# Two attention layers with adapters, then a routed feed-forward stage

A Trainium2 kernel in raw Bass, and a series of changes to it. Each change is traced through the code, then its result is given.

Five engine programs run side by side and are ordered by semaphores alone. The first attention layer steps through slots b from -2 to 8: the tensor engine projects, scores and transposes in shared PSUM banks, Vector masks eight chunks of four heads per item, Scalar exponentiates them, and GpSimd normalizes them and adds the dense bias into the two-slot `xb`. The second layer walks 64 items (8 groups by 8 batch rows) and prepares items one and two ahead, with cache rows loaded into `ck` and `cv` and two of four probability heads rearranged through DRAM. Its first items are started from inside the last slots of the first layer. The feed-forward stage follows on the accumulated rows in `hacc`.

## The inputs

The reference program's inputs, by name, type and shape:

~~~text
x: float32 [8, 128, 512]
itok_B_1_7: int32 [8]
itok_Bx16_0_63: int32 [8, 16]
itok_B_207_1644: int32 [8]
L0_cond_weight: float32 [512, 512]
L0_cond_bias: float32 [512]
L0_cond_lora_a_weights: float32 [8, 16, 512]
L0_cond_lora_b_weights: float32 [8, 512, 16]
L0_cond_scaling_factors: float32 [8]
L0_attn_w_qkv: float32 [768, 512]
L0_attn_b_qkv: float32 [768]
L0_attn_w_dense: float32 [512, 512]
L0_attn_b_dense: float32 [512]
L0_cond2_Wq: float32 [4096, 512]
L0_cond2_Wk: float32 [1024, 512]
L0_cond2_Wv: float32 [1024, 512]
L0_cond2_Wo: float32 [512, 4096]
L0_cond2_q_norm_w: float32 [128]
L0_cond2_k_norm_w: float32 [128]
L0_cond2_k_cache: float32 [64, 32, 8, 128]
L0_cond2_v_cache: float32 [64, 32, 8, 128]
L0_ffn_W: float32 [512, 512]
L0_ffn_b: float32 [512]
L0_ffn_A: float32 [64, 512]
L0_ffn_B: float32 [512, 64]
L0_ffn_gate_w: float32 [4, 512]
L0_ffn_gate_b: float32 [4]
~~~

## The kernel

This version passes the check below. Parts that the changes do not touch are left out, as marked.

~~~python
from contextlib import ExitStack
import numpy as np
import concourse.bass as bass
from concourse import mybir
ALU = mybir.AluOpType
ACT = mybir.ActivationFunctionType
AX = mybir.AxisListType
F32 = mybir.dt.float32
F32R = mybir.dt.float32r
BF16 = mybir.dt.bfloat16
I32 = mybir.dt.int32
P = 128
B, S, D = 8, 128, 512
KT = D // P
H1, G1, D1 = 32, 8, 16
R1 = 16
C1 = 8
QKV1 = (H1 + 2 * G1) * D1
G, REP, HD = 8, 4, 128
PAGES, PSIZE, NPP = 64, 32, 16
L = PSIZE * NPP
LT = L // P
NT = LT + 1
QKV2 = (REP + 2) * HD
SCALE2 = 1.0 / float(np.sqrt(HD))
EPS = 1e-6
EARLY = 12
TAIL = 8
ITEM = 4
LAST = B - 1
BY_DMA = (0, 1)
BY_PE = (2, 3)
QUAD = 32
MASKED = -1e30
TWO_PI = (6.28125, 0.0019350051879882812, 3.019916050e-07)
RANKS = (8, 16, 32, 64)
MAXR, NR = 64, 4
W3 = D + NR + MAXR
def wait(eng, sem, value):
    if isinstance(value, int) and value <= 0:
        return
    eng.wait_ge(sem, value)
def hold(eng):
    eng.nop(nofuse=True)
def wide(ap, n):
    return ap.unsqueeze(2).broadcast_to([ap.shape[0], ap.shape[1], n])
def over(ap, n):
    return ap.unsqueeze(1).broadcast_to([ap.shape[0], n, ap.shape[1]])
# ... lines 49 to 51 left out
def phase1(nc, ctx, t, x1t_h, x1t_l, ident, consts, raw, raw_in, x1_dram, kv_dram, pages, gathered, ps):
    with ExitStack() as memory:
        sb = lambda n, s, d=F32: memory.enter_context(nc.sbuf_tensor("a_" + n, s, d))
        sem = lambda n: ctx.enter_context(nc.semaphore("a_" + n))
        SC, PT, M0, M1, M2 = (0, 1, 2, 3), 4, 5, 6, 7
        ROWS = 32
        NQK = H1 + G1
# ... lines 59 to 85 left out
        vz = sb("vz", [P, 2, G1, 2, D1])
        cxt = sb("cxt", [P, KT, P])
        wd = sb("wd", [P, KT, D])
        b_dense = sb("b_dense", [P, D])
        causal = sb("causal", [P, P])
        blocks = sb("blocks", [P, 2])
        xin = sb("xin", [P, D])
        xb = sb("xb", [P, 2, D])
        x1 = sb("x1", [P, 2, D])
        mn = sb("mn", [P, H1])
        rs = sb("rs", [P, H1])
        ri = sb("ri", [P, H1])
        scrap = sb("scrap", [P, 2 * D1])
        la_in, lb_in, b_cond_in, kv_in = sem("la_in"), sem("lb_in"), sem("b_cond_in"), sem("kv_in")
        wc_in = [sem(f"wc_in{o}") for o in range(KT)]
        qkv_in, rest_in, ids_in = sem("qkv_in"), sem("rest_in"), sem("ids_in")
        adapters_in, id_sb, chosen_sb = sem("adapters_in"), sem("id_sb"), sem("chosen_sb")
        xt_in, xin_in = sem("xt_in"), sem("xin_in")
        low_ps, low_sb, yt_ps, yt_sb = sem("low_ps"), sem("low_sb"), sem("yt_ps"), sem("yt_sb")
        q_ps, kv_ps, qkv_sb = sem("q_ps"), sem("kv_ps"), sem("qkv_sb")
        rope_ab, rope_done, v_sb = sem("rope_ab"), sem("rope_done"), sem("v_sb")
        rope_first = sem("rope_first")
        qt_ps, kt_ps, qt_sb, bd_sb = sem("qt_ps"), sem("kt_ps"), sem("qt_sb"), sem("bd_sb")
        sc_ps, masked, exp_done = sem("sc_ps"), sem("masked"), sem("exp_done")
        pt_ps, pv_done = sem("pt_ps"), sem("pv_done")
        pt_sb = [sem("pt_sb_dve"), sem("pt_sb_act")]
        ri_sb, pn_sb, cxt_sb, zero_sb = sem("ri_sb"), sem("pn_sb"), sem("cxt_sb"), sem("zero_sb")
        de_ps, xb_sb, x1_sb, x1_out = sem("de_ps"), sem("xb_sb"), sem("x1_sb"), sem("x1_out")
        xt_ps, xh_sb, xl_sb = sem("xt_ps"), sem("xh_sb"), sem("xl_sb")
        def slots(slot):
            for b in range(-2, B + 1):
                slot(b)
        def inside(b):
            return 0 <= b < B
        def context_bank(b):
            return M2 if inside(b + 2) else M0
        choice = ((adapters, "adapters"), (ls, "ls"), (which, "which"))
        qkv_small = ((b_qkv, "b_qkv"), (cos, "cos"), (sin, "sin"), (ident, "ident"))
        QKV_LOADS = 1 + len(qkv_small)
        rest = ((blocks, "blocks"), (causal, "causal"), (wd, "wd"), (b_dense, "b_dense"))
        def run_sync(sp, ahead):
            def load(b):
                wait(sp, yt_ps, b)
                sp.dma_start(xt[:], t["xt"][:, :, bass.ds(b, 1), :].rearrange("p k b s -> p k (b s)")).then_inc(xt_in, 16)
            def load_in(b):
                wait(sp, xb_sb, b)
                sp.dma_start(xin[:], t["x"][bass.ds(b, 1)].rearrange("b s d -> (b s) d")).then_inc(xin_in, 16)
            def store(b):
                sp.wait_ge(x1_sb, b + 1)
                sp.dma_start(x1_dram[bass.ds(b, 1)].rearrange("b s d -> (b s) d"), x1[:, b % 2]).then_inc(x1_out, 16)
            cache_rows, first_out_weights = ahead
            load(0)
            sp.dma_start(la[:], t["la"]).then_inc(la_in, 16)
            sp.dma_start(lb[:], t["lb"]).then_inc(lb_in, 16)
            for o in range(KT):
                cols = slice(o * P, (o + 1) * P)
                sp.dma_start(wc[:, :, cols], t["wc"][:, :, cols]).then_inc(wc_in[o], 16)
            sp.dma_start(b_cond[:], t["b_cond"]).then_inc(b_cond_in, 16)
            sp.dma_start(wq[:, :, 0:D], t["wq"][:, :, 0:D]).then_inc(qkv_in, 16)
            for dst, name in qkv_small:
                sp.dma_start(dst[:], t[name]).then_inc(qkv_in, 16)
            sp.dma_start(wq[:, :, D:], t["wq"][:, :, D:]).then_inc(kv_in, 16)
            load_key_row(sp)
            for dst, name in rest:
                sp.dma_start(dst[:], t[name]).then_inc(rest_in, 16)
            for c in range(KT):
                sp.dma_start(raw[:, c], t["w2"][0, c]).then_inc(raw_in[c], 16)
            sp.wait_ge(ids_in, 16)
            def slot(b):
                if inside(b - 2):
                    store(b - 2)
                if inside(b):
                    load_in(b)
                if b == LAST:
                    sp.wait_ge(gathered, 16 * EARLY * B)
                    cache_rows(Item(0, 0))
                if b == LAST + 1:
                    cache_rows(Item(0, 1))
                    first_out_weights()
                if inside(b + 2) and b > -2:
                    load(b + 2)
                if -2 < b < LAST:
                    for n in range((b + 1) * EARLY, (b + 2) * EARLY):
                        gather(sp, t, pages, kv_dram, gathered, n)
                if b >= LAST:
                    first = EARLY * B + TAIL * (b - LAST)
                    for n in range(first, first + TAIL):
                        gather(sp, t, pages, kv_dram, gathered, n)
            slots(slot)
            store(B - 1)
        def run_tensor(pe, ahead):
            def low_rank(a):
                if a == 0:
# ... lines 179 to 197 left out
            def project_q(a):
# ... lines 199 to 202 left out
                for k in range(KT):
                    mm = pe.matmul(ps[:, M2, :], yt[:, k], wq[:, k, 0:D], start=k == 0, stop=k == KT - 1)
                mm.then_inc(q_ps, 1)
            def project_kv(a):
                if a == 0:
# ... lines 208 to 212 left out
            def turn_k(a):
                pe.wait_ge(rope_done, a + 1)
                wait(pe, cxt_sb, a - 1)
                flat = kr[:].rearrange("p g j d -> p (g j d)")
                for k in range(KT):
# ... lines 218 to 224 left out
            def scores(b, half):
                if half == 0:
                    pe.wait_ge(qt_sb, b + 1)
                    pe.wait_ge(bd_sb, b + 1)
                wait(pe, masked, 8 * b + 4 * half)
                for k in (2 * half, 2 * half + 1):
                    cols = slice(k % 2 * 2 * P, (k % 2 + 1) * 2 * P)
                    for r in range(4):
# ... lines 233 to 235 left out
                        if k % 2 == 1:
                            mm.then_inc(sc_ps, 1)
            def turn_probs(b, c):
                pe.wait_ge(pn_sb, 8 * b + c + 1)
                wait(pe, pt_sb[(c + 1) % 2], 4 * b + (c + 1) // 2)
                for j in range(4):
# ... lines 242 to 260 left out
            def dense(d):
                if d == 0:
                    pe.wait_ge(rest_in, 16 * len(rest))
                pe.wait_ge(cxt_sb, d + 1)
                if inside(d + 2):
                    pe.wait_ge(low_sb, d + 3)
# ... lines 267 to 276 left out
            def slot(b):
                if inside(b - 1):
                    turn_probs(b - 1, 6)
                if b == LAST + 1:
                    pe.wait_ge(masked, 8 * B)
                    next_scores(Item(0, 0), 0)
                if inside(b + 1):
# ... lines 284 to 332 left out
        def run_scalar(act, ahead):
            def low_out(a):
# ... lines 335 to 337 left out
                wait(act, yt_ps, a)
                act.activation(low[:], ps[:, M0, 0:P], ACT.Copy, scale=chosen[:, a:a + 1]).then_inc(low_sb, 1)
            def y_out(a):
                if a == 0:
                    act.wait_ge(b_cond_in, 16)
                act.wait_ge(yt_ps, a + 1)
                wait(act, kv_ps, a)
                wait(act, q_ps, a)
                for o in range(KT):
                    op = act.activation(yt[:, o], ps[:, M1, o * P:(o + 1) * P], ACT.Identity, bias=b_cond[:, o:o + 1])
                op.then_inc(yt_sb, 1)
            def qt_out(a):
                act.wait_ge(qt_ps, a + 1)
                wait(act, sc_ps, 8 * a)
                act.activation(qt[:].rearrange("p k s -> p (k s)"), ps[:, M1, :], ACT.Copy).then_inc(qt_sb, 1)
            def exponent(b, c):
                act.wait_ge(masked, 8 * b + c + 1)
                wait(act, pt_ps, 8 * b + c - 3)
                for j in range(4):
                    h = 4 * c + j
                    op = act.activation(pr[:, c % 4, j], sm[:, c % 2, j], ACT.Exp, bias=mn[:, h:h + 1],
                                        scale=-1.0, accum_out=rs[:, h:h + 1])
                op.then_inc(exp_done, 1)
            def probs_out(b, c):
                act.wait_ge(pt_ps, 8 * b + c + 1)
                wait(act, pv_done, b - 1)
                act.activation(pt[:, b % 2, c].rearrange("p j s -> p (j s)"), ps[:, PT, :], ACT.Copy).then_inc(pt_sb[1], 1)
            def context_out(d):
                act.wait_ge(pv_done, d + 1)
                wait(act, de_ps, d)
                act.activation(cxt[:].rearrange("p k s -> p (k s)"), ps[:, context_bank(d), :], ACT.Copy).then_inc(cxt_sb, 1)
            def x1_high(d):
                act.wait_ge(xt_ps, d + 1)
# ... lines 371 to 432 left out
            for dst, name in choice:
                act.dma_start(dst[:], t[name]).then_inc(adapters_in, 16)
            act.wait_ge(zero_sb, 1)
            act.activation(scrap[:], vz[:, 0, 0], ACT.Copy)
            act.dma_start(pages[:], t["pages"]).then_inc(ids_in, 16)
            load_tables(act)
            slots(slot)
        def run_vector(dve, ahead):
            def choose_adapters():
                dve.wait_ge(adapters_in, 16 * len(choice))
                dve.tensor_copy(adapter_f[:], adapters[:]).then_inc(id_sb, 1)
                dve.wait_ge(id_sb, 1)
                dve.tensor_scalar(chosen[:], adapter_f[:], which[:, 0:1], ls[:, 0:1], ALU.is_equal, ALU.mult).then_inc(chosen_sb, 1)
            def kv_out(a):
                dve.wait_ge(kv_ps, a + 1)
                wait(dve, rope_ab, a)
                wait(dve, v_sb, a)
                dve.tensor_tensor(qkv[:, D:], ps[:, M1, 0:QKV1 - D], b_qkv[:, D:], ALU.add).then_inc(qkv_sb, 1)
            def q_out(a):
                if a == 0:
                    dve.wait_ge(qkv_in, 16 * QKV_LOADS)
                dve.wait_ge(q_ps, a + 1)
                wait(dve, rope_ab, a)
                wait(dve, v_sb, a)
                dve.tensor_tensor(qkv[:, 0:D], ps[:, M2, :], b_qkv[:, 0:D], ALU.add).then_inc(qkv_sb, 1)
            def rope_of_first():
                dve.wait_ge(qkv_sb, 2)
                qk = qkv[:, 0:NQK * D1].rearrange("p (h d) -> p h d", d=D1)
                half = D1 // 2
                dve.tensor_tensor(rope_a[:], qk, over(cos[:], NQK), ALU.mult)
                dve.tensor_tensor(rope_b[:, :, 0:half], qk[:, :, half:], over(sin[:, 0:half], NQK), ALU.mult).then_inc(rope_first, 1)
            def rope_sum(a):
                if a == 0:
                    dve.wait_ge(rope_first, 1)
                dve.wait_ge(rope_ab, a + 1)
                wait(dve, kt_ps, a)
# ... lines 469 to 472 left out
                dve.tensor_tensor(kr[:], rope_a[:, H1:].unsqueeze(2).broadcast_to(shape),
                                  rope_b[:, H1:].unsqueeze(2).broadcast_to(shape), ALU.add).then_inc(rope_done, 1)
            def keys_out(a):
                if a == 0:
                    dve.wait_ge(rest_in, 16 * len(rest))
                dve.wait_ge(kt_ps, a + 1)
                wait(dve, sc_ps, 8 * a)
                for j in range(2):
                    op = dve.tensor_scalar(bd[:, :, j], ps[:, M2, :].rearrange("p (k s) -> p k s", s=P), blocks[:, j:j + 1], None, ALU.mult)
                op.then_inc(bd_sb, 1)
            def mask(b, c):
                dve.wait_ge(sc_ps, 8 * b + c + 1)
                wait(dve, exp_done, 8 * b + c - 1)
                hold(dve)
                for j in range(4):
                    h = 4 * c + j
                    op = dve.tensor_tensor_reduce(sm[:, c % 2, j], ps[:, SC[c % 4], j * P:(j + 1) * P], causal[:], -1.0 / D1, -MASKED,
                                                  ALU.add, ALU.min, mn[:, h:h + 1])
                op.then_inc(masked, 1)
            def probs_out(b, c):
                dve.wait_ge(pt_ps, 8 * b + c + 1)
                wait(dve, pv_done, b - 1)
                dve.tensor_copy(pt[:, b % 2, c].rearrange("p j s -> p (j s)"), ps[:, PT, :]).then_inc(pt_sb[0], 1)
            def invert(b, c):
                dve.wait_ge(exp_done, 8 * b + c + 1)
                heads = slice(4 * c, 4 * c + 4)
                dve.reciprocal(ri[:, heads], rs[:, heads]).then_inc(ri_sb, 1)
            def residual(d):
                dve.wait_ge(de_ps, d + 1)
                dve.wait_ge(xb_sb, d + 1)
                wait(dve, xt_ps, d - 1)
                wait(dve, x1_out, 16 * (d - 1))
                dve.tensor_tensor(x1[:, d % 2], ps[:, M0, :], xb[:, d % 2], ALU.add).then_inc(x1_sb, 1)
            def x1_rest(d):
                dve.wait_ge(xh_sb, d + 1)
                dve.tensor_tensor(x1t_l[:, bass.ds(d, 1)].rearrange("p b k s -> p (b k s)"), ps[:, M0, :],
                                  x1t_h[:, bass.ds(d, 1)].rearrange("p b k s -> p (b k s)"), ALU.subtract).then_inc(xl_sb, 1)
            next_products, next_values, next_queries, next_keys, next_minima, next_low_weights, next_low_kv_weights = ahead
            def slot(b):
                if inside(b):
                    mask(b, 2)
                    mask(b, 3)
                    invert(b, 0)
                if b == 1:
                    table_cosines(dve)
                if b in (2, 3):
                    table_products(dve, b - 2)
# ... lines 520 to 545 left out
                    mask(b, 6)
                    probs_out(b, 2)
                    invert(b, 4)
                if inside(b + 1):
                    rope_sum(b + 1)
                if inside(b):
                    mask(b, 7)
                    invert(b, 5)
                if b == LAST + 1:
                    next_minima(Item(0, 0), 0)
                if b == LAST + 1:
                    next_products(Item(0, 1))
                if inside(b - 1):
                    residual(b - 1)
                if b == LAST:
                    next_values(Item(0, 0))
                if inside(b + 1):
                    keys_out(b + 1)
                if b == -1:
# ... lines 565 to 584 left out
        def run_gpsimd(pool, ahead):
            def rope(a):
# ... lines 587 to 590 left out
                if a > 0:
                    pool.tensor_tensor(rope_a[:], qk, over(cos[:], NQK), ALU.mult)
                    pool.tensor_tensor(rope_b[:, :, 0:half], qk[:, :, half:], over(sin[:, 0:half], NQK), ALU.mult)
                pool.tensor_tensor(rope_b[:, :, half:], qk[:, :, 0:half], over(sin[:, half:], NQK), ALU.mult).then_inc(rope_ab, 1)
            def values(a):
                pool.wait_ge(qkv_sb, 2 * (a + 1))
# ... lines 597 to 602 left out
            def normalize(b, c):
                pool.wait_ge(ri_sb, 8 * b + c + 1)
                pool.tensor_tensor(pr[:, c % 4], pr[:, c % 4], wide(ri[:, 4 * c:4 * c + 4], P), ALU.mult).then_inc(pn_sb, 1)
            def with_bias(b):
                if b == 0:
                    pool.wait_ge(rest_in, 16 * len(rest))
                pool.wait_ge(xin_in, 16 * (b + 1))
                wait(pool, x1_sb, b - 1)
                pool.tensor_tensor(xb[:, b % 2], xin[:], b_dense[:], ALU.add).then_inc(xb_sb, 1)
            next_q_weights, next_kv_weights, next_queries, next_rms, next_keys, next_cache_keys, next_cache_values = ahead
            def slot(b):
                if inside(b - 1):
                    normalize(b - 1, 6)
                    normalize(b - 1, 7)
                if inside(b):
                    values(b)
                    normalize(b, 0)
                    normalize(b, 1)
                    normalize(b, 2)
                if inside(b + 1):
                    rope(b + 1)
                if inside(b):
                    normalize(b, 3)
                if b == LAST - 1:
                    next_q_weights(0, range(0, 1))
                if inside(b):
                    with_bias(b)
                if b == LAST:
                    next_queries(Item(0, 0))
                if b == LAST - 1:
                    next_q_weights(0, range(1, 2))
                if inside(b):
                    normalize(b, 4)
                    normalize(b, 5)
                if b == LAST:
                    next_rms(Item(0, 0))
                    next_keys(Item(0, 0))
                if b == LAST:
                    next_cache_keys(Item(0, 0))
                if b == LAST + 1:
                    next_cache_values(Item(0, 0))
                if b == LAST + 1:
                    next_queries(Item(0, 1))
            pool.memset(vz[:], 0.0).then_inc(zero_sb, 1)
            pool.wait_ge(zero_sb, 1)
            pool.wait_ge(qkv_in, 16 * QKV_LOADS)
            slots(slot)
    return (run_sync, run_tensor, run_scalar, run_vector, run_gpsimd), (xl_sb, x1_out)
def tables(nc, ctx, memory, t, consts):
    mask_row, cw, sw = consts
    sb = lambda n, s, d=F32: memory.enter_context(nc.sbuf_tensor("t_" + n, s, d))
    sem = lambda n: ctx.enter_context(nc.semaphore("t_" + n))
# ... lines 655 to 672 left out
    def load_key_row(sp):
        sp.dma_start(key_row[:], t["key_row"]).then_inc(key_row_in, 16)
# ... lines 675 to 706 left out
    def table_sines(act):
        act.wait_ge(step, 9)
        act.activation(sine[:], angle[:], ACT.Sin).then_inc(sines, 1)
        act.activation(half_sine[:], angle[:], ACT.Sin, scale=0.5).then_inc(sines, 1)
    return load_tables, load_key_row, table_angles, table_masks, table_cosines, table_products, table_sines
def phase2_consts(nc, ctx):
    sb = lambda n, s, d: ctx.enter_context(nc.sbuf_tensor(n, s, d))
    return (sb("mask_row", [P, B, NT * P], BF16),
            sb("cw", [P, B, 2, HD], F32), sb("sw", [P, B, 2, HD], F32))
class Item:
    def __init__(self, g, b):
        self.g, self.b = (g, b) if b < B else (g + 1, b - B)
        self.n = self.g * B + self.b
    def ahead(self, k):
        return Item(self.g, self.b + k)
    def before(self):
# ... lines 723 to 725 left out
    def exists(self):
        return not (isinstance(self.g, int) and self.g >= G)
def phase3(nc, ctx, t, ident, w_h, w_l, x1t_l, cw, sw, raw, hacc, x1_dram, out, ps, x1_out,
           k_ps, qab_sb, kab_sb, wql_sb, wkvl_sb, qtl_sb, knl_sb, mn_sb, pl_sb, h_sb):
    sb = lambda n, s, d=F32: ctx.enter_context(nc.sbuf_tensor("c_" + n, s, d))
    sem = lambda n: ctx.enter_context(nc.semaphore("c_" + n))
    NX = NR + MAXR
    DONE = G * B
    CUT = W3 // 2
    F, GL = (0, 2, 4), (7, 1, 5, 3, 1, 5, 3, 1)
# ... lines 736 to 740 left out
    HT, LT = 6, 7
    def free(tile, b):
        return tile[:, b].rearrange("p k s -> p (k s)")
# ... lines 744 to 764 left out
    def flat(ap):
        return ap.rearrange("p a b -> p (a b)")
# ... lines 767 to 769 left out
    def load(sp):
        sp.wait_ge(wql_sb, KT * (G + 1))
        sp.wait_ge(wkvl_sb, G + 1)
        sp.dma_start(bt, t["bt"]).then_inc(weights_in, 16)
        sp.dma_start(b_ffn, t["b_ffn"]).then_inc(weights_in, 16)
        sp.wait_ge(qab_sb, DONE)
        sp.wait_ge(kab_sb, DONE)
        sp.wait_ge(x1_out, 16 * B)
        for b in range(B):
            sp.dma_start(x1[b], x1_dram[b]).then_inc(x1_in, 16)
# ... lines 780 to 799 left out
    def gate(pe, b):
# ... lines 801 to 810 left out
        product(pe, b, second_of(b), slice(CUT, W3), True).then_inc(gl_ps, 1)
    def rest(pe, b):
        if b == 0:
            pe.wait_ge(mn_sb, REP * DONE)
# ... lines 815 to 862 left out
    def choose(dve, b):
# ... lines 864 to 866 left out
        dve.wait_ge(gl_ps, b + 1)
        dve.tensor_tensor(sc[:, k], gate_of(b)[:, 0:NR], b_gate[:], ALU.add).then_inc(sc_sb, 1)
        dve.wait_ge(sc_sb, b + 1)
        dve.tensor_reduce(top[:, k:k + 1], sc[:, k], AX.X, ALU.max).then_inc(top_sb, 1)
        dve.wait_ge(top_sb, b + 1)
        dve.scalar_tensor_tensor(out=weight[:, k], in0=sc[:, k], scalar=top[:, k:k + 1], in1=first[:],
                                 op0=ALU.is_ge, op1=ALU.mult).then_inc(weight_sb, 1)
        dve.wait_ge(weight_sb, b + 1)
        dve.tensor_reduce(expert[:, k:k + 1], weight[:, k], AX.X, ALU.max).then_inc(expert_sb, 1)
        dve.wait_ge(expert_sb, b + 1)
        wait(dve, lowt_ps, b - 1)
# ... lines 878 to 888 left out
    def finish(dve, b):
        dve.wait_ge(done_ps, b + 1)
        dve.tensor_tensor(hacc[:, b], rows_of(b), hacc[:, b], ALU.add).then_inc(y_sb, 1)
    def rows_dve(dve):
        add_second(dve, 0)
# ... lines 894 to 902 left out
    def prepare(pool):
# ... lines 904 to 906 left out
        for b in range(B):
            pool.wait_ge(ht_ps, b + 1)
            pool.tensor_tensor(hacc[:, b], x1[b], b_ffn, ALU.add).then_inc(xb_sb, 1)
    return ((load_small, load, store), (turn, gate, rest, low_rank, batches), (h_out, split_b, rows_act),
            (h_rest, choose, rows_dve), prepare)
def phase2(nc, t, x1t_h, x1t_l, ident, consts, raw, raw_in, half, kv_dram, x1_dram, out, pages, gathered, ps, first_stage):
    mask_row, cw, sw = consts
    with ExitStack() as ctx:
        sb = lambda n, s, d=F32: ctx.enter_context(nc.sbuf_tensor("b_" + n, s, d))
        sem = lambda n: ctx.enter_context(nc.semaphore("b_" + n))
        (sync_first, tensor_first, scalar_first, vector_first, gpsimd_first), (xl_sb, x1_out) = first_stage
        SC, PT, OT, SM, PJQ, PJK = 0, 2, 4, 5, 6, 7
        OUT = (SM, OT, OT, SM)
        NK = NT * P
        CUT = NK // 2
        LEAD = 512 - CUT
# ... lines 923 to 963 left out
        def slots(eng, slot):
            def head(g):
                for b in range(B):
                    m = Item(g, b)
                    one, two = m.ahead(1), m.ahead(2)
                    slot(m, one if one.exists() else None, two if two.exists() else None, m.before())
            for g in range(G):
                head(g)
        def swapped(ap, h):
            return ap.rearrange("p (h t d) -> p h t d", h=h, t=2)[:, :, ::-1, :]
        def halves(ap, h):
            return ap.rearrange("p h (t d) -> p h t d", t=2)
        def kv_width(g):
            return W3 - D if isinstance(g, int) and g == G else QKV2 - D
# ... lines 978 to 981 left out
        blocks_dram = nc.dram_tensor("blocks_of_probs", [len(BY_DMA), P, NK], F32).ap()
        def by_quadrant(ap):
            return ap.rearrange("p (c t j) -> p c t j", c=LT, j=QUAD)
        def by_tile(ap):
            return ap.rearrange("p (t c j) -> p c t j", c=LT, j=QUAD)
# ... lines 987 to 990 left out
        def _(sp):
            def chunk(g, c):
                if c < KT:
                    wait(sp, wol_sb, KT * (g - 1) + c + 1)
                else:
                    wait(sp, wql_sb, KT * (g + 1))
                    wait(sp, wkvl_sb, g + 1)
                if isinstance(g, int) and g == G:
                    src = t["w3"][c:c + 1]
                else:
                    src = t["w2"][bass.ds(g, 1), c] if c < KT else t["wo2"][bass.ds(g, 1), c - KT]
                sp.dma_start(raw[:, c % KT, 0:src.shape[-1]], src.rearrange("g p n -> (g p) n")).then_inc(raw_in[c % KT], 16)
            def key_rows(m):
                wait(sp, kcl_sb, m.n)
                keys = kv_dram[m.b, m.g, :, 0:HD * PSIZE].rearrange("j (d s) -> d j s", d=HD)
                sp.dma_start(ck[:].rearrange("p (j s) -> p j s", s=PSIZE), keys).then_inc(ck_in, 16)
            def value_rows(m):
                wait(sp, vcl_sb, m.n)
                for q in range(LT):
                    rows_of = kv_dram[m.b, m.g, :, HD * PSIZE:].rearrange("(t q) (s d) -> q s t d", q=LT, d=HD)[q]
                    sp.dma_start(cv[q * PSIZE:(q + 1) * PSIZE], rows_of).then_inc(cv_in, 16)
            def blocks_away(m, h):
                d = BY_DMA.index(h)
                sp.wait_ge(blk_sb, len(BY_DMA) * m.n + d + 1)
                wait(sp, moved_in[d], 16 * LT * m.n)
                sp.dma_start(blocks_dram[d], blk[:, d]).then_inc(blk_out[d], 16)
            def blocks_back(m, h):
                d = BY_DMA.index(h)
                sp.wait_ge(blk_out[d], 16 * (m.n + 1))
                wait(sp, ml_sb, len(BY_DMA) * (m.n - 1) + d + 1)
                for c in range(LT):
                    rows_of = blocks_dram[d].rearrange("(a i) (c n) -> c i a n", a=LT, c=LT)[c]
                    sp.dma_start(moved[c * QUAD:(c + 1) * QUAD, d].rearrange("p (a n) -> p a n", a=LT), rows_of).then_inc(moved_in[d], 16)
            def slot(m, one, two, last):
                if m:
                    blocks_away(m, 0)
                    blocks_back(m, 0)
                    blocks_away(m, 1)
                if two and two.g == 0 and two.b == 6:
                    sp.wait_ge(gathered, 16 * NPP * B)
                if two:
                    key_rows(two)
                blocks_back(m, 1)
                if two:
                    value_rows(two)
                if two and two.g == 0 and two.b in (2, 3, 4, 5):
                    first = EARLY * B + 2 * TAIL + ITEM * (two.b - 2)
                    for n in range(first, first + ITEM):
                        gather(sp, t, pages, kv_dram, gathered, n)
                if m and m.b == 3:
                    for c in range(KT):
                        chunk(m.g + 1, c)
                if m and m.b == 7 and one:
                    for c in range(KT, 2 * KT):
                        chunk(m.g + 1, c)
            def rows(m):
                key_rows(m)
                value_rows(m)
            def first_out_weights():
                for c in range(KT, 2 * KT):
                    chunk(0, c)
            load_small, load, store = sp_ffn
            sync_first(sp, (rows, first_out_weights))
            slots(sp, slot)
            load_small(sp)
            load(sp)
            store(sp)
        @block.tensor
        def _(pe):
# ... lines 1060 to 1089 left out
            def scores(m, h):
# ... lines 1091 to 1097 left out
                for bank, place, keys in ((SC, slice(LEAD, 512), slice(0, CUT)), (SC + 1, slice(0, CUT), slice(CUT, NK))):
                    mm = three(ps[:, bank, place], (qt_h[:, k, q], qt_l[:, k, q]), (kt_h[:, k, keys], kt_l[:, k, keys]))
                mm.then_inc(sc_ps, 1)
            def turn_probs(m, h):
                pe.wait_ge(exp_sb, REP * m.n + h + 1)
# ... lines 1103 to 1136 left out
            turn_rows, gate_rows, rest_rows, low_rows, batches = pe_ffn
            def slot(m, one, two, last):
                before = last.before() if last else None
                scores(m, 1)
                if before:
                    out(before, 2)
                    out(before, 3)
                if one:
                    turn_q(one)
                scores(m, 2)
                if last:
                    values_of_highs(last)
                scores(m, 3)
                if last:
                    values_of_lows(last)
                if one:
                    turn_new(one)
                turn_probs(m, 2)
                if two:
                    project_q(two)
                if m.n == end.n:
                    gate_rows(pe, 0)
                if m.n == end.n - 1:
                    turn_rows(pe, 0)
                if last:
                    out(last, 0)
                    out(last, 1)
                if one:
                    scores(one, 0)
                if two:
                    project_kv(two)
                if m.n == end.n - 1:
                    turn_rows(pe, 1)
                if m.n == end.n:
                    rest_rows(pe, 0)
                turn_probs(m, 3)
# ... lines 1173 to 1185 left out
        def _(act):
            def q_weights(g, c):
                if c == 0:
                    wait(act, q_ps, B * g)
                act.wait_ge(raw_in[c], 16 * (2 * g + 1))
                act.activation(w_h[:, c, 0:D], raw[:, c, 0:D], ACT.Copy).then_inc(wqh_sb, 1)
            def kv_weights(g):
                wait(act, k_ps, B * g)
                cols = slice(D, D + kv_width(g))
                act.activation(w_h[:, :, cols], raw[:, :, cols], ACT.Copy).then_inc(wkvh_sb, 1)
            def out_weights(g, c):
                act.wait_ge(raw_in[c], 16 * (2 * g + 2))
                wait(act, wo_ps, REP * (B * g - 1) + c + 1)
                act.activation(wo_h[:, c], raw[:, c, 0:D], ACT.Copy).then_inc(woh_sb, 1)
            def squares(m):
                act.wait_ge(qab_sb, m.n + 1)
                wait(act, rstd_sb, m.n)
                for h in range(REP):
                    op = act.activation(squares_out[:, h], ps[:, PJQ, h * P:(h + 1) * P], ACT.Square, accum_out=ss[:, h:h + 1])
                op.then_inc(qsq_sb, 1)
            def new_kv(m):
                act.wait_ge(k_ps, m.n + 1)
                wait(act, rstd_sb, m.n)
                act.activation(squares_out[:, REP], ps[:, PJK, 0:HD], ACT.Square, accum_out=ss[:, REP:REP + 1]).then_inc(ksq_sb, 1)
                wait(act, pv_ps, m.n - 3)
                act.activation(vn_h[:, m.b % 4], ps[:, PJK, HD:2 * HD], ACT.Copy).then_inc(vnh_sb, 1)
            def queries(m):
                act.wait_ge(qt_ps, m.n + 1)
                wait(act, sc_ps, REP * (m.n - 1))
                act.activation(qt_h[:, m.b % 2], ps[:, PJQ, :], ACT.Copy).then_inc(qth_sb, 1)
            def cache_keys(m):
                act.wait_ge(ck_in, 16 * (m.n + 1))
                wait(act, sc_ps, REP * (m.n - 1))
                act.activation(kt_h[:, m.b % 2, 0:L], ck[:], ACT.Copy).then_inc(kch_sb, 1)
            def new_keys(m):
# ... lines 1221 to 1230 left out
            def exponent(m, h):
                act.wait_ge(mn_sb, REP * m.n + h + 1)
                if h < 2:
                    wait(act, blk_sb, len(BY_DMA) * (m.n - 1) + turned_by_dve(h + 2))
                    wait(act, pt_ps, len(BY_PE) * (m.n - 1) + turned_by_pe(h + 2))
                else:
                    wait(act, blk_sb, len(BY_DMA) * m.n + turned_by_dve(h - 2))
                    wait(act, pt_ps, len(BY_PE) * m.n + turned_by_pe(h - 2))
                if h == 0:
                    wait(act, ri_sb, m.n - 1)
                act.activation(pf[:, h % 2], sm[:, h % 2], ACT.Exp, bias=mn[:, m.b % 2, h:h + 1],
                               scale=-1.0, accum_out=rs[:, m.b % 2, h:h + 1]).then_inc(exp_sb, 1)
            def high(m, h):
                act.wait_ge(pt_ps, len(BY_PE) * m.n + BY_PE.index(h) + 1)
# ... lines 1245 to 1256 left out
            h_out, split_b, rows_act = act_ffn
            def slot(m, one, two, last):
                if m.n == 0:
                    exponent(m, 0)
                if one:
                    new_kv(one)
                if last:
                    high(last, 3)
                exponent(m, 1)
                if m.n == end.n:
                    h_out(act, 1)
                if one:
                    queries(one)
                if m.b == 6:
                    q_weights(m.g + 1, 2)
                    q_weights(m.g + 1, 3)
                if one:
                    cache_keys(one)
                if m.b == 1:
                    out_weights(m.g, 2)
                    out_weights(m.g, 3)
                exponent(m, 2)
                if m.b == 6:
                    kv_weights(m.g + 1)
                high_moved(m, 0)
                if last:
                    output(last)
                exponent(m, 3)
                high(m, 2)
                if one:
                    new_keys(one)
                    cache_values(one)
                high_moved(m, 1)
                if m.n == end.n - 1:
                    h_out(act, 0)
                if two:
                    squares(two)
                if m.b == 0:
                    out_weights(m.g, 0)
                    out_weights(m.g, 1)
                if m.b == 5:
                    q_weights(m.g + 1, 0)
                    q_weights(m.g + 1, 1)
                if one:
                    exponent(one, 0)
# ... lines 1302 to 1309 left out
        def _(dve):
            def rope_products(m):
                dve.wait_ge(q_ps, m.n + 1)
                wait(dve, qt_ps, m.n)
                q = ps[:, PJQ, :]
                dve.tensor_tensor(ra[:], q.rearrange("p (h d) -> p h d", h=REP), over(cw[:, m.b, 0], REP), ALU.mult)
                sines = sw[:, m.b, 0].rearrange("p (t d) -> p t d", t=2).unsqueeze(1).broadcast_to([P, REP, 2, HD // 2])
                dve.tensor_tensor(halves(rb[:], REP), swapped(q, REP), sines, ALU.mult).then_inc(qab_sb, 1)
            def new_values(m):
                dve.wait_ge(vnh_sb, m.n + 1)
# ... lines 1320 to 1324 left out
                dve.tensor_tensor(kb[:].rearrange("p (t d) -> p t d", t=2), turned,
                                  sw[:, m.b, 1].rearrange("p (t d) -> p t d", t=2), ALU.mult).then_inc(kab_sb, 1)
            def queries(m):
                dve.wait_ge(qth_sb, m.n + 1)
# ... lines 1329 to 1332 left out
            def minima(m, h):
                dve.wait_ge(sc_ps, REP * m.n + h + 1)
                dve.wait_ge(rstd_sb, m.n + 1)
                wait(dve, exp_sb, REP * m.n + h - 1)
                hold(dve)
                dve.tensor_tensor_reduce(sm[:, h % 2], score_row, mask_row[:, m.b], rstd[:, m.b % 4, h:h + 1], -MASKED, ALU.add, ALU.min,
                                         mn[:, m.b % 2, h:h + 1]).then_inc(mn_sb, 1)
            def invert(m):
                dve.wait_ge(exp_sb, REP * (m.n + 1))
                dve.reciprocal(ri[:, m.b % 2], rs[:, m.b % 2]).then_inc(ri_sb, 1)
            def turn_blocks(m, h):
                d = BY_DMA.index(h)
# ... lines 1345 to 1357 left out
            def accumulate(m, h):
                dve.wait_ge(wo_ps, REP * m.n + h + 1)
                if h == 0:
                    dve.wait_ge(ri_sb, m.n + 1)
                wait(dve, h_sb, REP * m.n + h)
                hold(dve)
                share = ri[:, m.b % 2, h:h + 1]
                if m.g == 0 and h == 0:
                    dve.tensor_scalar(hacc[:, m.b], ps[:, OUT[h], :], share, None, ALU.mult).then_inc(h_sb, 1)
                    return
                dve.scalar_tensor_tensor(out=hacc[:, m.b], in0=ps[:, OUT[h], :], scalar=share, in1=hacc[:, m.b],
                                         op0=ALU.mult, op1=ALU.add).then_inc(h_sb, 1)
            h_rest, choose, rows_dve = dve_ffn
            def slot(m, one, two, last):
                before = last.before() if last else None
                turn_blocks(m, 0)
                minima(m, 1)
                if before:
                    accumulate(before, 2)
                if one:
                    new_values(one)
                if last:
                    low(last, 3)
                minima(m, 2)
                turn_blocks(m, 1)
                if before:
                    accumulate(before, 3)
                if m.n == end.n:
                    h_rest(dve, 1)
                if one:
                    queries(one)
                minima(m, 3)
                if last:
                    output(last)
                    invert(last)
                low(m, 2)
                if one:
                    new_keys(one)
                if m.n == end.n - 1:
                    h_rest(dve, 0)
                if two:
                    rope_products(two)
                if last:
                    accumulate(last, 0)
                if one:
                    minima(one, 0)
                if last:
                    accumulate(last, 1)
# ... lines 1406 to 1425 left out
        def _(pool):
# ... lines 1427 to 1437 left out
            def rms(m):
# ... lines 1439 to 1441 left out
                r = rstd[:, m.b % 4]
                pool.tensor_scalar(r, ss[:], 1.0 / HD, EPS, ALU.mult, ALU.add).then_inc(ms_sb, 1)
                pool.wait_ge(ms_sb, m.n + 1)
                pool.tensor_tensor(r, r, half[:], ALU.pow).then_inc(rstd_sb, 1)
            def rope_queries(m):
                pool.wait_ge(qab_sb, m.n + 1)
                pool.tensor_tensor(ra[:], ra[:], rb[:], ALU.add).then_inc(qr_sb, 1)
            def rope_keys(m):
# ... lines 1450 to 1467 left out
            def slot(m, one, two, last):
                if one:
                    rms(one)
                    rope_keys(one)
                if m.b == 6:
                    q_weights(m.g + 1, range(2, KT))
                if one:
                    cache_keys(one)
                if m.b == 1:
                    out_weights(m.g, 2)
                    out_weights(m.g, 3)
                if m.b == 6:
                    kv_weights(m.g + 1)
                low_moved(m, 0)
                if one:
                    cache_values(one)
                low_moved(m, 1)
                if two:
                    rope_queries(two)
                if m.b == 0:
                    out_weights(m.g, 0)
                    out_weights(m.g, 1)
                if m.b == 5:
                    q_weights(m.g + 1, range(2))
# ... lines 1492 to 1496 left out
def build_program(nc, t, out):
    x1_dram = nc.dram_tensor("x1", [B, S, D], F32).ap()
    kv_dram = nc.dram_tensor("kv_of_batch", [B, G, NPP, 2 * HD * PSIZE], F32).ap()
    with ExitStack() as ctx:
        sb = lambda n, s, d=F32: ctx.enter_context(nc.sbuf_tensor(n, s, d))
# ... lines 1502 to 1504 left out
        gathered = ctx.enter_context(nc.semaphore("gathered"))
        raw_in = [ctx.enter_context(nc.semaphore(f"raw_in{c}")) for c in range(KT)]
        ps = ctx.enter_context(nc.psum_tensor("ps", [P, 8, 512], F32))
# ... lines 1508 to 1513 left out
def host_arrays(**i):
# ... lines 1515 to 1541 left out
    t["blocks"] = np.tile(np.kron(np.eye(2, dtype=np.float32), np.ones((D1, 1), np.float32)), (4, 1))
# ... lines 1543 to 1564 left out
def kernel(**inputs):
# ... lines 1566 to 1569 left out
    t = {name: nc.dram_tensor(f"in_{name}", a.shape, mybir.dt.from_np(a.dtype), kind="ExternalInput").ap()
         for name, a in arrays.items()}
    out = nc.dram_tensor("out", [B, S, D], F32, kind="ExternalOutput").ap()
# ... lines 1573 to 1576 left out
~~~

## The check

Each version is built for the chip and then run in the instruction-level simulator with its race detector on. The run must end, and the outputs must be finite and agree with the reference within bounds. A version can fail by a data race (a PSUM bank conflict among them), a semaphore race, a deadlock, NaN or inf, wrong values, a read of memory that it has not written, or a refusal by the build. The simulator fills memory that was never written with NaN and refuses most reads of bytes that still belong to an earlier tile.

## Change 1, to the kernel above

~~~diff
--- before.py
+++ after.py
@@ -1198,7 +1198,7 @@
                 wait(act, wo_ps, REP * (B * g - 1) + c + 1)
                 act.activation(wo_h[:, c], raw[:, c, 0:D], ACT.Copy).then_inc(woh_sb, 1)
             def squares(m):
-                act.wait_ge(qab_sb, m.n + 1)
+                act.wait_ge(q_ps, m.n + 1)
                 wait(act, rstd_sb, m.n)
                 for h in range(REP):
                     op = act.activation(squares_out[:, h], ps[:, PJQ, h * P:(h + 1) * P], ACT.Square, accum_out=ss[:, h:h + 1])
~~~

The change makes `squares` on the Scalar engine wait for `q_ps`, the query projection's matmuls, where it waited for `qab_sb`, the Vector engine's rope products. Two things are to be checked: whether `squares` and `rope_products` never access the `PJQ` bank of `ps` at the same time, and whether `ss` is rewritten only after `rms` has read the previous item's sums.

`PJQ` is bank 6. `rope_products(m)` reads all 512 of its columns twice, after `dve.wait_ge(q_ps, m.n + 1)`. `squares(m)` reads the same columns in four slices of 128, now after `act.wait_ge(q_ps, m.n + 1)`. For item 0 the other guards, `wait(dve, qt_ps, m.n)` and `wait(act, rstd_sb, m.n)`, carry 0 and are dropped. When the projection brings `q_ps` to 1, both waits are met.

`qab_sb`, set by the second product, is no longer awaited by `squares`, and `rope_products` waits for nothing that `squares` signals. Vector's reads and Scalar's reads cover partitions 0 to 127 of one bank in no order. The Trainium skill's PSUM page counts two engines on one bank and quadrant as a collision, reads against reads included, with no arbitration.

`rms` of the previous item reads `ss`, waits for its `ms_sb`, and its `ALU.pow` then brings `rstd_sb` to m.n. `squares(m)` waits for that value, so `ss` is safe. The version breaks on bank 6, and a chip could return corrupted reads too.

Verdict: it fails with a data race.

Result: the version failed with a data race.

~~~text
PsumBankConflict: PSUM bank conflict (core 0): DVE READ(ps) and the earlier Activation READ(ps) both use PSUM bank 6, partitions 0-31, and nothing orders them: the earlier instruction is Activation instruction #353 and engine DVE is only synchronized with Activation instructions through #345. Two engines may not access one 2048-byte PSUM bank within the same 32-partition quadrant at the same time, reads included and whether or not their bytes overlap (here partitions 0-127 on Activation and 0-127 on DVE): the bank is one single-ported RAM per partition and the hardware does not arbitrate. On trn2 the NEFF runs to completion and NRT reports TRAINIUM_NC_ERROR_TYPE_PSUM_COLLISION (NRT_EXEC_COMPLETED_WITH_ERR, code 1004), a colliding read can return corrupted data and a colliding Activation or DVE write is mostly dropped; measured for every pairing of a PE write, an Activation read or write and a DVE read or write in one block, clean across quadrants and across banks. Order the two with a semaphore wait, or put them on different banks. (neuron-cc's scheduler fences such pairs, in a pass concourse does not run; Tile serializes the accesses to each PSUM bank.)
[cut]
~~~

## Change 2, to the kernel above

~~~diff
--- before.py
+++ after.py
@@ -92,7 +92,8 @@
         xin = sb("xin", [P, D])
         xb = sb("xb", [P, 2, D])
         x1 = sb("x1", [P, 2, D])
-        mn = sb("mn", [P, H1])
+        mx = sb("mx", [P, H1])
+        nb = sb("nb", [P, H1])
         rs = sb("rs", [P, H1])
         ri = sb("ri", [P, H1])
         scrap = sb("scrap", [P, 2 * D1])
@@ -106,7 +107,7 @@
         rope_ab, rope_done, v_sb = sem("rope_ab"), sem("rope_done"), sem("v_sb")
         rope_first = sem("rope_first")
         qt_ps, kt_ps, qt_sb, bd_sb = sem("qt_ps"), sem("kt_ps"), sem("qt_sb"), sem("bd_sb")
-        sc_ps, masked, exp_done = sem("sc_ps"), sem("masked"), sem("exp_done")
+        sc_ps, masked, bias_sb, exp_done = sem("sc_ps"), sem("masked"), sem("bias_sb"), sem("exp_done")
         pt_ps, pv_done = sem("pt_ps"), sem("pv_done")
         pt_sb = [sem("pt_sb_dve"), sem("pt_sb_act")]
         ri_sb, pn_sb, cxt_sb, zero_sb = sem("ri_sb"), sem("pn_sb"), sem("cxt_sb"), sem("zero_sb")
@@ -351,12 +352,12 @@
                 wait(act, sc_ps, 8 * a)
                 act.activation(qt[:].rearrange("p k s -> p (k s)"), ps[:, M1, :], ACT.Copy).then_inc(qt_sb, 1)
             def exponent(b, c):
-                act.wait_ge(masked, 8 * b + c + 1)
+                act.wait_ge(bias_sb, 8 * b + c + 1)
                 wait(act, pt_ps, 8 * b + c - 3)
                 for j in range(4):
                     h = 4 * c + j
-                    op = act.activation(pr[:, c % 4, j], sm[:, c % 2, j], ACT.Exp, bias=mn[:, h:h + 1],
-                                        scale=-1.0, accum_out=rs[:, h:h + 1])
+                    op = act.activation(pr[:, c % 4, j], sm[:, c % 2, j], ACT.Exp, bias=nb[:, h:h + 1],
+                                        scale=1.0 / D1, accum_out=rs[:, h:h + 1])
                 op.then_inc(exp_done, 1)
             def probs_out(b, c):
                 act.wait_ge(pt_ps, 8 * b + c + 1)
@@ -486,9 +487,11 @@
                 hold(dve)
                 for j in range(4):
                     h = 4 * c + j
-                    op = dve.tensor_tensor_reduce(sm[:, c % 2, j], ps[:, SC[c % 4], j * P:(j + 1) * P], causal[:], -1.0 / D1, -MASKED,
-                                                  ALU.add, ALU.min, mn[:, h:h + 1])
+                    op = dve.tensor_tensor_reduce(sm[:, c % 2, j], ps[:, SC[c % 4], j * P:(j + 1) * P], causal[:], 1.0, MASKED,
+                                                  ALU.add, ALU.max, mx[:, h:h + 1])
                 op.then_inc(masked, 1)
+                dve.wait_ge(masked, 8 * b + c + 1)
+                dve.tensor_scalar(nb[:, 4 * c:4 * c + 4], mx[:, 4 * c:4 * c + 4], -1.0 / D1, None, ALU.mult).then_inc(bias_sb, 1)
             def probs_out(b, c):
                 dve.wait_ge(pt_ps, 8 * b + c + 1)
                 wait(dve, pv_done, b - 1)
~~~

The change makes `mask` keep unscaled scores and their row maxima in `mx`, derives a scaled, negated bias `nb` signalled by `bias_sb`, and has `exponent` apply `1.0 / D1`. Two things are to be checked: whether entries masked by `causal` still become zero probabilities under the new scale, initial value and `ALU.max`, and whether each `nb` slice follows its complete `mx` slice and outlasts `exponent`'s reads.

The kernel's form folds `(score + causal) * (-1.0 / D1)` with `ALU.min` from `-MASKED`, and `exponent` negates it and adds `mn`. The new form keeps `score + causal`, folds with `ALU.max` from `MASKED`, and `exponent` applies `1.0 / D1` and adds `nb`, which is `mx` times `-1.0 / D1`. Both exponents equal (score + causal - max) / 16. `D1` is 16, so negating and scaling round nothing. The start value -1e30 gives way to any ordinary score. Masked entries therefore enter `ACT.Exp` with the same far negative number and come out zero.

Four reduces fill `mx[:, 4c:4c+4]`, and the fourth increments `masked`. Vector's queue is strict FIFO, and `dve.wait_ge(masked, 8 * b + c + 1)` stands before the `tensor_scalar`, the semaphore that the Trainium skill's VectorE page requires for a same-engine read after write. `exponent(b, c)` waits for `bias_sb` at 8b+c+1, one increment per `mask`, so `sm` is complete too. Before `nb` is rewritten, `mask(b, c)` waits for `exp_done` at 8b+c-1. The previous reader, `exponent(b - 1, c)`, brings it to 8b+c-7, so every read is finished.

Verdict: it passes the check.

Result: the version passed the check.

## Change 3, to the kernel above

~~~diff
--- before.py
+++ after.py
@@ -1000,11 +1000,10 @@
                 else:
                     src = t["w2"][bass.ds(g, 1), c] if c < KT else t["wo2"][bass.ds(g, 1), c - KT]
                 sp.dma_start(raw[:, c % KT, 0:src.shape[-1]], src.rearrange("g p n -> (g p) n")).then_inc(raw_in[c % KT], 16)
-            def key_rows(m):
+            def rows(m):
                 wait(sp, kcl_sb, m.n)
                 keys = kv_dram[m.b, m.g, :, 0:HD * PSIZE].rearrange("j (d s) -> d j s", d=HD)
                 sp.dma_start(ck[:].rearrange("p (j s) -> p j s", s=PSIZE), keys).then_inc(ck_in, 16)
-            def value_rows(m):
                 wait(sp, vcl_sb, m.n)
                 for q in range(LT):
                     rows_of = kv_dram[m.b, m.g, :, HD * PSIZE:].rearrange("(t q) (s d) -> q s t d", q=LT, d=HD)[q]
@@ -1026,13 +1025,11 @@
                     blocks_away(m, 0)
                     blocks_back(m, 0)
                     blocks_away(m, 1)
+                    blocks_back(m, 1)
                 if two and two.g == 0 and two.b == 6:
                     sp.wait_ge(gathered, 16 * NPP * B)
                 if two:
-                    key_rows(two)
-                blocks_back(m, 1)
-                if two:
-                    value_rows(two)
+                    rows(two)
                 if two and two.g == 0 and two.b in (2, 3, 4, 5):
                     first = EARLY * B + 2 * TAIL + ITEM * (two.b - 2)
                     for n in range(first, first + ITEM):
@@ -1043,9 +1040,6 @@
                 if m and m.b == 7 and one:
                     for c in range(KT, 2 * KT):
                         chunk(m.g + 1, c)
-            def rows(m):
-                key_rows(m)
-                value_rows(m)
             def first_out_weights():
                 for c in range(KT, 2 * KT):
                     chunk(0, c)
~~~

The change merges `key_rows` and `value_rows` into one `rows` and issues `blocks_back(m, 1)` before the loads of item `two` instead of between them. Two things are to be checked: whether the waits in `blocks_back(m, 1)` can be met without the key load now queued behind it, and whether `ck` and `cv` are each refilled only after `kcl_sb` and `vcl_sb` show their previous rows consumed.

`blocks_back(m, 1)` waits for `blk_out[1]` at 16(m.n+1), the completion of `blocks_away(m, 1)`, which is already issued ahead of it. It also waits for `ml_sb` at 2(m.n-1)+2, that is 2m.n: two blocks for each item through m-1. GpSimd treats those blocks in slot m-1, in `low_moved(m - 1, 0)` and `low_moved(m - 1, 1)`, where the cache calls are for item m. The load now queued behind is for item m+2, whose `cache_keys` call stands in slot m+1 on Scalar and GpSimd. Item m's rows left the sync queue two slots earlier. Neither wait leads back to the delayed load, so no circle closes.

In `rows`, `wait(sp, kcl_sb, m.n)` still stands directly before the one `ck` load and `wait(sp, vcl_sb, m.n)` directly before the four `cv` loads. For item m+2 both ask for m.n+2, one count for each of the items 0 to m+1. Issuing later cannot weaken a wait on a rising count, and `gathered` is still awaited before `rows(two)` at `two.b == 6`. Each buffer is refilled only after its previous rows are consumed.

Verdict: it passes the check.

Result: the version passed the check.
